# A change to a kernel

A Trainium2 kernel in raw Bass. Each change is traced through the code before it is run; then its result is given, and at the end why.

## The inputs

From the reference program:

~~~python
kernel_name = 'mk_flamingo_gated_d4_seqx_r8_f85d6c'
~~~

The reference program's inputs, by name, type and shape:

~~~text
x: float32 [128, 64, 128]
ctx_1024: float32 [128, 64, 128]
g_xattn: float32 [4]
g_ffn: float32 [4]
L0_xattn_gamma_x: float32 [128]
L0_xattn_beta_x: float32 [128]
L0_xattn_gamma_l: float32 [128]
L0_xattn_beta_l: float32 [128]
L0_xattn_Wq: float32 [128, 512]
L0_xattn_Wkv: float32 [128, 1024]
L0_xattn_Wo: float32 [512, 128]
L0_ffn_gate_w: float32 [8, 128]
L0_ffn_We: float32 [8, 128, 128]
L1_xattn_ln1_g: float32 [128]
L1_xattn_ln1_b: float32 [128]
L1_xattn_ln2_g: float32 [128]
L1_xattn_ln2_b: float32 [128]
L1_xattn_Wq: float32 [128, 128]
L1_xattn_Wk: float32 [128, 128]
L1_xattn_Wv: float32 [128, 128]
L1_xattn_Wfc: float32 [128, 128]
L1_ffn_W_fc: float32 [512, 128]
L1_ffn_W_proj: float32 [128, 512]
L2_xattn_Wk: float32 [128, 128]
L2_xattn_Wv: float32 [128, 128]
L2_xattn_bv: float32 [128]
L2_xattn_Wq: float32 [128, 128]
L2_xattn_bq: float32 [128]
L2_xattn_Wo: float32 [128, 128]
L2_xattn_bo: float32 [128]
L2_ffn_Wr: float32 [128, 8]
L2_ffn_br: float32 [8]
L2_ffn_W1: float32 [8, 128, 192]
L2_ffn_b1: float32 [8, 192]
L2_ffn_W2: float32 [8, 192, 128]
L2_ffn_b2: float32 [8, 128]
L3_xattn_WQ: float32 [128, 128]
L3_xattn_WK: float32 [128, 128]
L3_xattn_WV: float32 [128, 128]
L3_ffn_w_gate: float32 [384, 128]
L3_ffn_w_up: float32 [384, 128]
L3_ffn_w_down: float32 [128, 384]
~~~

## The kernel

This version passes the check below. Parts that the changes do not touch are left out, as marked.

~~~python
from contextlib import ExitStack
import concourse.bass as bass
from concourse import mybir
ALU = mybir.AluOpType
ACT = mybir.ActivationFunctionType
AX = mybir.AxisListType
F32 = mybir.dt.float32
I16 = mybir.dt.int16
U16 = mybir.dt.uint16
U32 = mybir.dt.uint32
P = 128
SEQ = 64
D = 128
PAIR = P // SEQ
EPS = 1e-5
EXPERTS = 8
GROUP = 4
GCOLS = GROUP * P
# ... lines 19 to 37 left out
        self.idx, self.par = idx, par
# ... lines 39 to 43 left out
    def __init__(self, sem, per=1, base=0):
        self.sem, self.per, self.base = sem, per, base
# ... lines 46 to 52 left out
    def at(self, t):
        return self.sems[t.par]
# ... lines 55 to 57 left out
        for sem in self.sems:
# ... lines 59 to 62 left out
class Kit:
    def __init__(self, nc, ctx, args, out):
# ... lines 65 to 69 left out
        self.arena = self.sb("arena", [P, 30720])
        self.taken, self.fronts, self.sems, self.counted = 0, {}, {}, {}
        self.ident = self.konst[:, C_IDENT:C_IDENT + P]
# ... lines 73 to 80 left out
        self.z1T_dram = nc.dram_tensor("z1T_scratch", [self.T, P, P], F32, kind="Internal").ap()
# ... lines 82 to 84 left out
    def sem(self, name):
        return self.ctx.enter_context(self.nc.semaphore(name))
# ... lines 87 to 91 left out
        sem, base = self.shared_sem(name)
# ... lines 93 to 96 left out
    def transfers(self, n, name, per=1):
        (even, base), (odd, _) = (self.shared_sem(name + side) for side in ("_even", "_odd"))
# ... lines 99 to 103 left out
    def take(self, cols):
        a = self.arena[:, self.taken:self.taken + cols]
        self.taken += cols
        assert self.taken <= 30720, self.taken
        return a
# ... lines 109 to 136 left out
def prepare(k):
    nc, a, ps = k.nc, k.a, k.psum
# ... lines 139 to 158 left out
    k.wr2, k.br2 = sb("wr2", [P, EXPERTS]), sb("br2", [P, EXPERTS])
    k.w1s, k.w1tail = sb("w1s", [P, EXPERTS, P]), sb("w1tail", [P, EXPERTS // 2, P])
    k.w2a, k.w2b = sb("w2a", [P, EXPERTS, D]), sb("w2b", [P, EXPERTS // 2, D])
    k.b1c, k.b2r = sb("b1c", [P, CHUNKS2]), sb("b2r", [EXPERTS, D])
# ... lines 163 to 172 left out
    loads = [
        (k.konst[:, :], a["shape_constants"]),
        (gates_raw[:, 0:4], a["g_xattn"].partition_broadcast(P)),
        (gates_raw[:, 4:8], a["g_ffn"].partition_broadcast(P)),
# ... lines 177 to 183 left out
        (k.wr2[:, :], a["L2_ffn_Wr"]), (k.br2[:, :], a["L2_ffn_br"].partition_broadcast(P)),
# ... lines 185 to 209 left out
    loads.append((k.b2r[:, :], a["L2_ffn_b2"]))
# ... lines 211 to 220 left out
    def scalar(act):
# ... lines 222 to 226 left out
        act.activation(k.spike_gate[:, :], k.gates[:, 5:6], ACT.Copy, scale=1.0 / SPIKE_STEPS).then_inc(gates_ready, 1)
        act.wait_ge(turned, 1)
        for dst, src in ((k.wfc1[:, :], ps[:, 0, :]), (k.wpr1[:, :, :].rearrange("p c d -> p (c d)"), ps[:, 1, :]),
                         (woT, ps[:, 2, 0:D]), (k.wg0[:, :], ps[:, 2, 2 * D:2 * D + EXPERTS]),
                         (k.b1c[:, :], ps[:, 2, 3 * D:3 * D + CHUNKS2])):
            act.activation(dst, src, ACT.Copy).then_inc(turned_sb, 1)
        act.wait_ge(gates_ready, 1)
        act.activation(k.B[1][:, :], ps[:, 2, D:2 * D], ACT.Copy, scale=k.gates[:, 3:4]).then_inc(turned_sb, 1)
        act.wait_ge(turned, 2)
        for i, w in enumerate((k.wup3, k.wgt3, k.wdn3)):
            act.activation(w[:, :, :].rearrange("p c d -> p (c d)"), ps[:, 3 + i, 0:3 * D], ACT.Copy).then_inc(turned_sb, 1)
        act.wait_ge(folded, 1)
        act.activation(k.A[0][:, :], ps[:, 6, 0:D], ACT.Copy).then_inc(folded_sb, 1)
        act.activation(k.A[1][:, :], ps[:, 6, D:2 * D], ACT.Copy).then_inc(folded_sb, 1)
        act.activation(k.bqk[:, :], ps[:, 6, 2 * D:2 * D + 1], ACT.Copy).then_inc(folded_sb, 1)
        act.wait_ge(folded, 2)
        act.activation(k.B[0][:, :], ps[:, 7, 0:D], ACT.Copy, scale=k.gates[:, 2:3]).then_inc(folded_sb, 1)
        act.activation(k.bout[:, :], ps[:, 7, D:2 * D], ACT.Copy, scale=k.gates[:, 2:3]).then_inc(folded_sb, 1)
# ... lines 245 to 263 left out
    def tensor(pe):
        all_loaded(pe)
        for c in range(4):
            pe.transpose(ps[:, 0, c * P:(c + 1) * P], fc_raw[:, c * D:(c + 1) * D], k.ident)
            pe.transpose(ps[:, 1, c * P:(c + 1) * P], pr_raw[:, c * P:(c + 1) * P], k.ident)
        pe.transpose(ps[:, 2, 0:D], w2_raw[:, 3 * D:4 * D], k.ident)
        pe.transpose(ps[:, 2, D:2 * D], w3_raw[:, 2 * D:3 * D], k.ident)
# ... lines 271 to 278 left out
        for w in range(3):
            for c in range(3):
                flat = q_deq[:, w].rearrange("p b i -> p (b i)")[:, c * P:(c + 1) * P]
                mm = pe.transpose(ps[:, 3 + w, c * P:(c + 1) * P], flat, k.ident)
# ... lines 283 to 298 left out
def attention0(k, no):
    nc, ps, T = k.nc, k.psum, k.T
# ... lines 301 to 303 left out
    two = lambda n: [k.take(n) for _ in range(2)]
    cin, zh = two(D), two(D)
    Z = [z.rearrange("p (b s i) -> p b s i", b=PAIR, s=2) for z in (k.take(2 * P) for _ in range(3))]
# ... lines 307 to 312 left out
    low, total, rec = (k.take(H0).rearrange("p (o c) -> p o c", o=2) for _ in range(3))
# ... lines 314 to 354 left out
    def tensor(pe):
        k.ready(pe)
        def body(at):
# ... lines 358 to 400 left out
            if t := at(2):
                pe.wait_ge(*f["xhat_ready"](t))
                pe.wait_ge(*s["zhat"](t))
                pe.transpose(ps[:, XT, 2 * P:3 * P], k.xh[:, t.par, :], k.ident)
                pe.transpose(ps[:, XT, 3 * P:4 * P], zh[t.par], k.ident).then_inc(f["xT_psum"].sem, 1)
# ... lines 406 to 410 left out
            if t := at(0):
                for b in range(PAIR):
# ... lines 413 to 419 left out
                    for c in range(HPAIRS):
                        mm = pe.transpose(ps[:, b, c * P:(c + 1) * P], prob[:, b, c * P:(c + 1) * P], k.ident)
# ... lines 422 to 489 left out
    def scalar(act):
# ... lines 491 to 497 left out
        def body(at):
            if t := at(1):
# ... lines 500 to 502 left out
                act.activation(kc, ps[:, 0, :], ACT.Copy).then_inc(s["kc"].sem, 1)
            if t := at(0):
                weights(t, 0)
            if t := at(-1):
                act.wait_ge(*s["av"](t))
                act.activation(oT, ps[:, AV, :], ACT.Copy).then_inc(s["ot_sb"].sem, 1)
            if t := at(0):
                weights(t, 1)
            if t := at(1):
                act.wait_ge(*s["q_psum"](t))
                act.activation(QT.rearrange("p c b i -> p (c b i)"), ps[:, 3, :], ACT.Copy, scale=HD0 ** -0.5)\
                    .then_inc(s["q_sb"].sem, 1)
                act.wait_ge(*s["k_psum"](t))
                act.activation(KT[:, :, 1], ps[:, 1, :].rearrange("p (c b i) -> p c b i", c=HPAIRS, b=PAIR),
                               ACT.Copy).then_inc(s["klat"].sem, 1)
            if t := at(0):
                for n in range(2):
                    act.wait_ge(*s["v_psum"](t, n + 1))
                    act.activation(V[:, n], ps[:, V0 + n, :], ACT.Copy).then_inc(s["v_sb"].sem, 1)
                    act.wait_ge(*s["pt_psum"](t, n + 1))
                    act.activation(probT[:, n].rearrange("p c n -> p (c n)"), ps[:, n, :], ACT.Copy)\
# ... lines 524 to 528 left out
class Route:
    OPS = 2 * GROUP + 3
    def __init__(self, k):
        self.k = k
        self.score = k.take(GROUP * EXPERTS).rearrange("p (j e) -> p j e", j=GROUP)
# ... lines 534 to 536 left out
        self.hit = [k.take(GROUP * EXPERTS).rearrange("p (j e) -> p j e", j=GROUP) for _ in range(2)]
        self.done = k.sig(k.T // GROUP, "routed", self.OPS)
    def run(self, dve, g):
        k, wide = self.k, [P, GROUP, EXPERTS]
        for j in range(GROUP):
            dve.max(self.best[:, j], self.score[:, j]).then_inc(self.done.sem, 1)
        dve.wait_ge(*self.done(g, GROUP))
        k.hold(dve)
        for j in range(GROUP):
            dve.max_index(self.where[:, j], self.best[:, j], self.score[:, j]).then_inc(self.done.sem, 1)
# ... lines 547 to 553 left out
def group_front(k, f, xTg, bank, twice=False):
# ... lines 555 to 581 left out
    def pe_part(pe, g):
# ... lines 583 to 585 left out
        for j in range(GROUP):
            mm = pe.transpose(k.psum[:, bank, j * P:(j + 1) * P], k.xh[:, j, :], k.ident)
        mm.then_inc(f["xT_psum"].sem, 1)
    def act_part(act, g):
        act.wait_ge(*f["xT_psum"](g))
        act.activation(xTg[g.par], k.psum[:, bank, :], ACT.Copy).then_inc(f["xT_sb"].sem, 1)
# ... lines 592 to 596 left out
class Combine:
    def __init__(self, k, f, experts, extra=False):
        self.k, self.f, self.experts, self.extra = k, f, experts, extra
        some = lambda slots, n: [k.take(n) for _ in range(slots)]
        self.scaled, self.pairs = some(2, 4 * D), some(2, 2 * D)
        self.rest, self.half = some(GROUP, D), some(2, D)
        self.s = k.sigs(k.T, dict(y_psum=1, scaled=4, summed=3 if extra else 2, acc=4))
    def scalar(self, act, g, j, coef, bank):
# ... lines 605 to 608 left out
        for i, e in enumerate(self.experts[1]):
            act.activation(self.scaled[t.par][:, i * D:(i + 1) * D], self.k.psum[:, bank, i * D:(i + 1) * D],
                           ACT.Copy, scale=coef[:, j, e:e + 1]).then_inc(s["scaled"].sem, 1)
    def gpsimd(self, pool, g, j, extra=None):
        s, t = self.s, sub(g, j)
        sc, pair, rest = self.scaled[t.par], self.pairs[t.par], self.rest[j]
        pool.wait_ge(*s["scaled"](t))
# ... lines 616 to 623 left out
    def vector(self, dve, g, j, coef, bank):
        s, t = self.s, sub(g, j)
        x, half = self.k.x[:, t.idx, :], self.half[t.par]
        def add(i, into, base):
            e = self.experts[0][i]
            return dve.scalar_tensor_tensor(out=into, in0=self.k.psum[:, bank, i * D:(i + 1) * D],
                                            scalar=coef[:, j, e:e + 1], in1=base, op0=ALU.mult, op1=ALU.add)
# ... lines 631 to 645 left out
def experts0(k, no):
    ps, G = k.psum, k.T // GROUP
# ... lines 648 to 650 left out
    xT = [k.take(GCOLS) for _ in range(LIVE)]
    xs = [v.rearrange("p (e n) -> p e n", e=EXPERTS) for v in (k.take(EXPERTS * GCOLS) for _ in range(2))]
    spread = [v.rearrange("p (j e n) -> p e j n", j=GROUP, e=EXPERTS)
              for v in (k.take(EXPERTS * GCOLS) for _ in range(2))]
# ... lines 655 to 659 left out
    coef = [k.take(GROUP * EXPERTS) for _ in range(2)]
    coefT = [k.take(P) for _ in range(2)]
    shift = k.take(GROUP)
    COLS = GROUP * EXPERTS
    XT, LOGITS, COEFT, OUT = 0, 1, 2, 3
    s = k.sigs(G, dict(shift=1, l_psum=1, l_sb=1, gap=1, share=2, part=1, coef=1, ct_psum=1, ct_sb=1, scaled=EXPERTS,
                       out_psum=1))
    coef_dram = k.nc.dram_tensor("coef0_scratch", [G, COLS, P], F32, kind="Internal").ap()
    coef_stored, coef_spread = k.transfers(G, "coef_stored"), k.transfers(G, "coef_spread")
    d_front, p_front, t_front, _ = group_front(k, f, None, XT)
    wide = [P, GROUP, EXPERTS]
    by_tile = lambda v: v.rearrange("p (j n) -> p j n", j=GROUP)
    def rows_of(g):
        return k.x[:, g.idx * GROUP:(g.idx + 1) * GROUP, :].rearrange("p j n -> p (j n)")
    def sync(sp):
        def body(at):
            if g := at(2):
                sp.wait_ge(*s["ct_sb"](g))
                sp.dma_start(coef_dram[g.idx], coefT[g.par][0:COLS, :]).then_inc(coef_stored.at(g), 16)
                sp.wait_ge(*coef_stored(g))
                if g.has(2):
                    sp.wait_ge(*s["scaled"](g.back(2)))
                sp.dma_start(spread[g.par].rearrange("p e j n -> p j e n"),
                             coef_dram[g.idx].rearrange("(j e) n -> j e n", j=GROUP).partition_broadcast(P))\
# ... lines 684 to 692 left out
    def tensor(pe):
        def outputs(g, j):
            if j == 0 and g.has(2):
                pe.wait_ge(*f["x_updated"](sub(g.back(2), GROUP - 1)))
            for n in range(EXPERTS):
                if j == 0:
                    pe.wait_ge(*s["scaled"](g, n + 1))
# ... lines 700 to 703 left out
        def body(at):
            if g := at(0):
                outputs(g, 0)
            if g := at(3):
# ... lines 708 to 710 left out
                for j in range(GROUP):
                    mm = pe.matmul(ps[:, LOGITS, j * EXPERTS:(j + 1) * EXPERTS], xT[g.idx % LIVE][:, j * P:(j + 1) * P],
                                   k.wg0[:, :], start=True, stop=True)
                mm.then_inc(s["l_psum"].sem, 1)
            if g := at(2):
                pe.wait_ge(*s["coef"](g))
                if g.has(1):
                    pe.wait_ge(*s["ct_sb"](g.back(1)))
                pe.transpose(ps[0:COLS, COEFT, 0:P], coef[g.par], k.ident).then_inc(s["ct_psum"].sem, 1)
# ... lines 720 to 722 left out
            if g := at(4):
# ... lines 724 to 726 left out
                for j in range(GROUP):
                    mm = pe.transpose(ps[:, XT, j * P:(j + 1) * P], k.xh[:, j, :], k.ident)
                mm.then_inc(f["xT_psum"].sem, 1)
        unrolled(G, 4, 0, body)
    def vector(dve):
        def top_two(g):
            dve.wait_ge(*s["l_psum"](g))
            if g.has(1):
                dve.wait_ge(*s["part"](g.back(1)))
            dve.tensor_copy(route.score, ps[:, LOGITS, 0:COLS].rearrange("p (j e) -> p j e", j=GROUP))\
# ... lines 737 to 741 left out
        def coefficients(g):
# ... lines 743 to 747 left out
            if g.has(2):
                dve.wait_ge(*s["ct_psum"](g.back(2)))
            dve.tensor_tensor(coef[g.par].rearrange("p (j e) -> p j e", j=GROUP), part[:, 0], part[:, 1], ALU.add)\
                .then_inc(s["coef"].sem, 1)
        def weigh(g, first, last):
# ... lines 753 to 757 left out
            for n in range(first, last):
                dve.tensor_tensor(by_tile(xs[g.par][:, n]), by_tile(xT[g.idx % LIVE]), spread[g.par][:, n], ALU.mult)\
                    .then_inc(s["scaled"].sem, 1)
        def body(at):
            old, nxt, far, new = at(-1), at(1), at(3), at(4)
# ... lines 763 to 771 left out
            if far:
                top_two(far)
# ... lines 774 to 779 left out
            if nxt:
                weigh(nxt, 0, 3)
            if far:
                coefficients(far)
            if nxt:
                weigh(nxt, 3, EXPERTS)
        unrolled(G, 4, 1, body)
    def scalar(act):
        def body(at):
# ... lines 789 to 794 left out
            if g := at(2):
                act.wait_ge(*s["ct_psum"](g))
                if g.has(2):
                    act.wait_ge(*coef_stored(g.back(2)))
                act.activation(coefT[g.par][0:COLS, :], ps[0:COLS, COEFT, 0:P], ACT.Copy).then_inc(s["ct_sb"].sem, 1)
            if g := at(4):
# ... lines 801 to 807 left out
                if g.has(LIVE):
                    act.wait_ge(*s["scaled"](g.back(LIVE)))
                act.activation(xT[g.idx % LIVE], ps[:, XT, :], ACT.Copy).then_inc(f["xT_sb"].sem, 1)
        unrolled(G, 4, 0, body)
    return dict(sync=sync, gpsimd=gpsimd, tensor=tensor, vector=vector, scalar=scalar)
def attention1(k, no):
    ps, T = k.psum, k.T
# ... lines 815 to 817 left out
    two = lambda n: [k.take(n) for _ in range(2)]
    HALF, ROWS = H1 // 2, 32
# ... lines 820 to 825 left out
    VB = [v.rearrange("p (b n h e) -> p b n h e", b=PAIR, h=2, e=NV)
          for v in (k.take(PAIR * H1 * NV) for _ in range(3))]
# ... lines 828 to 833 left out
    s = k.sigs(T, dict(
        zt=1, k_psum=1, vq_psum=1, k_sb=1, q_sb=1, km=1, vb=2, s_psum=1, smax=2, sshift=2, prob=2, pt_psum=2, pt_sb=2,
        av=1, recip=1, onorm=1, ot_psum=1, ot_sb=1, out_psum=1))
    preset = k.sem("A1_preset")
    PT, S = 2, 3
# ... lines 839 to 859 left out
    def tensor(pe):
        def weights_turned(t, n):
            pe.wait_ge(*s["prob"](t, n + 1))
            for c in range(4):
                mm = pe.transpose(ps[:, PT, c * P:(c + 1) * P],
                                  prob[t.par][:, n, 2 * c:2 * c + 2].rearrange("p h i -> p (h i)"), k.ident)
            mm.then_inc(s["pt_psum"].sem, 1)
        def body(at):
            if t := at(0):
# ... lines 869 to 872 left out
                for b in range(PAIR):
                    for r in range(4):
                        rows = slice(ROWS * r, ROWS * r + ROWS)
                        mm = pe.matmul(ps[64 * b:64 * b + 64, S + r, 0:QUARTER * SEQ],
                                       qT[t.par][rows, b * SEQ:(b + 1) * SEQ],
                                       KM[t.par][rows, b].rearrange("p h i -> p (h i)"), start=True, stop=True)
                mm.then_inc(s["s_psum"].sem, 1)
            if t := at(-2):
# ... lines 881 to 883 left out
                pe.transpose(ps[:, 0, 0:D], on, k.ident).then_inc(s["ot_psum"].sem, 1)
            if t := at(1):
# ... lines 886 to 888 left out
                pe.transpose(ps[:, 7, 3 * D:4 * D], k.xh[:, t.par, :], k.ident).then_inc(f["xT_psum"].sem, 1)
# ... lines 890 to 931 left out
    def vector(dve):
        def scores(n):
            return ps[:, S + 2 * n:S + 2 * n + 2, 0:QUARTER * SEQ].rearrange("p r (h i) -> p r h i", h=QUARTER)
        def maxima(t, n):
            dve.wait_ge(*s["s_psum"](t))
            dve.tensor_reduce(mx[:, n].rearrange("p (r h) -> p r h", r=2), scores(n), AX.X, ALU.max)\
                .then_inc(s["smax"].sem, 1)
        def shift(t, n):
            dve.wait_ge(*s["smax"](t, n + 1))
            dve.tensor_tensor(prob[t.par][:, n].rearrange("p (r h) i -> p r h i", r=2), scores(n),
# ... lines 942 to 979 left out
    def scalar(act):
# ... lines 981 to 985 left out
        def turned(t, n):
            act.wait_ge(*s["pt_psum"](t, n + 1))
            act.activation(probT[:, n], ps[:, PT, :], ACT.Copy).then_inc(s["pt_sb"].sem, 1)
        def body(at):
            if t := at(-2):
                act.wait_ge(*s["ot_psum"](t))
                act.activation(oT, ps[:, 0, 0:D], ACT.Copy).then_inc(s["ot_sb"].sem, 1)
# ... lines 993 to 1002 left out
            if t := at(2):
                act.wait_ge(*s["k_psum"](t))
                act.activation(kT[t.par], ps[:, 1, 3 * D:4 * D], ACT.Copy).then_inc(s["k_sb"].sem, 1)
            if t := at(1):
                act.activation(qT[t.par], ps[:, 1, 0:D], ACT.Copy).then_inc(s["q_sb"].sem, 1)
                for h in range(2):
                    rows = slice(64 * h, 64 * h + 64)
                    act.activation(VB[t.idx % 3][rows, :, :, h, 0:HD1],
                                   ps[rows, 1, D:3 * D].rearrange("p (b n h e) -> p b n h e", b=PAIR, h=2,
                                                                  e=HD1)[:, :, :, h],
                                   ACT.Copy).then_inc(s["vb"].sem, 1)
# ... lines 1014 to 1018 left out
def spike_thresholds():
    import numpy as np
    def count(bits):
        y = np.array([bits], np.int32).view(np.float32)
        mem, fired = np.zeros_like(y), 0
        for _ in range(SPIKE_STEPS):
# ... lines 1025 to 1027 left out
    at = lambda v: int(np.array([v], np.float32).view(np.int32)[0])
# ... lines 1029 to 1036 left out
def spiking1(k, no):
    ps, G = k.psum, k.T // GROUP
# ... lines 1039 to 1041 left out
    xTg = [k.take(GCOLS) for _ in range(2)]
    relu = k.take(NC * GCOLS).rearrange("p (c n) -> p c n", c=NC)
    sq = [v.rearrange("p (c n) -> p c n", c=NC) for v in (k.take(NC * GCOLS) for _ in range(2))]
    count = [k.take(GCOLS) for _ in range(2)]
    edges = spike_thresholds()
    s = k.sigs(G, dict(h_psum=NC, relu=NC, sq=NC, y_psum=1, count=SPIKE_STEPS))
    d_front, p_front, t_front, a_front = group_front(k, f, xTg, 0)
# ... lines 1049 to 1054 left out
    def tensor(pe):
        def body(at):
            if g := at(2):
                t_front(pe, g)
            if g := at(1):
                pe.wait_ge(*f["xT_sb"](g))
                for c in range(NC):
                    if g.has(1):
                        pe.wait_ge(*s["relu"](g.back(1), c + 1))
                    pe.matmul(ps[:, 1 + c, :], k.wfc1[:, c * P:(c + 1) * P], xTg[g.par], start=True, stop=True)\
# ... lines 1065 to 1130 left out
def context_attention(layer):
# ... lines 1132 to 1134 left out
    def stage(k, no):
        ps, G = k.psum, k.T // GROUP
        f = k.front(no)
        f.update(k.sigs(G, dict(xT_psum=1, xT_sb=1)))
        k.stage_memory()
        two = lambda n: [k.take(n) for _ in range(2)]
        by_tile = lambda v: v.rearrange("p (j n) -> p j n", j=GROUP)
        xh, xT, qT, pT = two(GCOLS), two(GCOLS), two(GCOLS), two(GCOLS)
        cT = two(GCOLS)
        VS = D + 1
        vb = [by_tile(k.take(GROUP * VS)) for _ in range(3)]
        prob = [by_tile(v) for v in two(GCOLS)]
        sm, shifted = by_tile(k.take(GROUP * SEQ)), [by_tile(v) for v in two(GROUP * SEQ)]
        xb = two(GCOLS)
        mx, rec = two(GROUP), k.take(GROUP)
        A, B = k.A[layer - 2], k.B[layer - 2]
        XT, Q, S, V, PT, OUT = 0, 1, 2, 3, 4, 5
        HALF = GROUP // 2
        names = dict(q_psum=1, q_sb=1, s_psum=1, smax=1, sshift=1, prob=PAIR, pt_psum=1, pt_sb=1, v_psum=1, v_sb=1,
# ... lines 1154 to 1159 left out
        d_front, p_front, _, _ = group_front(k, f, None, XT)
        def sync(sp):
            def body(at):
                if g := at(4):
# ... lines 1164 to 1166 left out
                    sp.dma_start(by_tile(cT[g.par]), ctxT_dram[g.idx]).then_inc(cT_loaded.at(g), 16)
            unrolled(G, 4, 0, body)
        def gpsimd(pool):
# ... lines 1170 to 1173 left out
            def body(at):
                if g := at(LEAD):
                    p_front(pool, g)
                if biased and (g := at(0)):
# ... lines 1178 to 1180 left out
                    pool.tensor_tensor(by_tile(xb[g.par]), k.x[:, g.idx * GROUP:(g.idx + 1) * GROUP, :],
# ... lines 1182 to 1184 left out
        def tensor(pe):
            pe.wait_ge(preset, 5)
            def body(at):
# ... lines 1188 to 1210 left out
                if g := at(4):
# ... lines 1212 to 1214 left out
                    for j in range(GROUP):
                        mm = pe.transpose(ps[:, XT, j * P:(j + 1) * P], xh[g.par][:, j * D:(j + 1) * D], k.ident)
                    mm.then_inc(f["xT_psum"].sem, 1)
                if g := at(1):
# ... lines 1219 to 1221 left out
                    for j in range(GROUP):
                        mm = pe.transpose(ps[:, PT, j * P:(j + 1) * P], prob[g.par][:, j], k.ident)
# ... lines 1224 to 1235 left out
        def vector(dve):
# ... lines 1237 to 1243 left out
                for j in range(GROUP):
                    if j % HALF == 0:
                        dve.wait_ge(*s["recip"](g, j // HALF + 1))
                        k.hold(dve)
                    x = k.x[:, g.idx * GROUP + j, :]
                    dve.scalar_tensor_tensor(out=x, in0=ps[:, OUT + j // HALF, j % HALF * VS:j % HALF * VS + D],
                                             scalar=rec[:, j:j + 1],
                                             in1=xb[g.par][:, j * D:(j + 1) * D] if biased else x,
                                             op0=ALU.mult, op1=ALU.add).then_inc(f["x_updated"].sem, 1)
            def softmax(g):
                dve.wait_ge(*s["s_psum"](g))
                src = by_tile(ps[:, S, 0:GROUP * SEQ])
                if masked:
                    dve.tensor_tensor(sm, src, k.konst[:, C_CAUSAL:C_CAUSAL + SEQ].unsqueeze(1)
                                      .broadcast_to([P, GROUP, SEQ]), ALU.mult).then_inc(s["masked"].sem, 1)
                    dve.wait_ge(*s["masked"](g))
                    src = sm
                dve.tensor_reduce(mx[g.par], src, AX.X, ALU.max).then_inc(s["smax"].sem, 1)
                dve.wait_ge(*s["smax"](g))
                if g.has(2):
                    dve.wait_ge(*s["prob"](g.back(2)))
                dve.tensor_tensor(shifted[g.par], src, mx[g.par].unsqueeze(2).broadcast_to([P, GROUP, SEQ]),
                                  ALU.subtract).then_inc(s["sshift"].sem, 1)
            def body(at):
                new, now, old = at(LEAD), at(2), at(-1)
                if new:
                    for j in range(GROUP):
                        d_front.stats(dve, new, j)
                    d_front.aggr(dve, new)
                if old:
                    update(old)
                if now:
                    softmax(now)
                if new:
                    if new.has(2):
                        dve.wait_ge(*f["xT_psum"](new.back(2)))
                    for j in range(GROUP):
                        tile_xhat(k, f, dve, sub(new, j), j, out=xh[new.par][:, j * D:(j + 1) * D])
            unrolled(G, LEAD, 1, body)
        def scalar(act):
            act.wait_ge(preset, 5)
            def body(at):
                if g := at(3):
                    act.wait_ge(*s["q_psum"](g))
                    if g.has(2):
                        act.wait_ge(*s["s_psum"](g.back(2)))
                    if biased:
                        act.activation(qT[g.par], ps[:, Q, :], ACT.Identity, bias=k.bqk[:, :])\
                            .then_inc(s["q_sb"].sem, 1)
                    else:
                        act.activation(qT[g.par], ps[:, Q, :], ACT.Copy).then_inc(s["q_sb"].sem, 1)
                if g := at(2):
                    act.wait_ge(*s["v_psum"](g))
                    if g.has(3):
                        act.wait_ge(*s["out_psum"](g.back(3)))
                    act.activation(vb[g.idx % 3][:, :, 0:D], by_tile(ps[:, V, :]), ACT.Copy).then_inc(s["v_sb"].sem, 1)
                if g := at(4):
                    act.wait_ge(*f["xT_psum"](g))
                    if g.has(2):
                        act.wait_ge(*s["q_psum"](g.back(2)))
                    act.activation(xT[g.par], ps[:, XT, :], ACT.Copy).then_inc(f["xT_sb"].sem, 1)
                if g := at(2):
                    act.wait_ge(*s["sshift"](g))
                    if g.has(2):
                        act.wait_ge(*s["pt_psum"](g.back(2)))
                    for b in range(PAIR):
                        rows = slice(64 * b, 64 * b + 64)
                        act.activation(prob[g.par][rows, :, b * SEQ:(b + 1) * SEQ], shifted[g.par][rows], ACT.Exp,
                                       scale=SCALE).then_inc(s["prob"].sem, 1)
                if g := at(1):
                    act.wait_ge(*s["pt_psum"](g))
                    if g.has(2):
                        act.wait_ge(*s["out_psum"](g.back(2)))
                    act.activation(pT[g.par], ps[:, PT, :], ACT.Copy).then_inc(s["pt_sb"].sem, 1)
            unrolled(G, 4, 0, body)
        return dict(sync=sync, gpsimd=gpsimd, tensor=tensor, vector=vector, scalar=scalar)
    return stage
def experts2(k, no):
    ps, G = k.psum, k.T // GROUP
    f = group_signals(k, no)
# ... lines 1324 to 1357 stand in the diff
        def body(at):
            if g := at(3):
                p_front(pool, g)
        steps(pool, G, 3, 0, body)
    def tensor(pe):
        def hidden(g, first):
            for c in range(first, first + 3):
                if c >= NHID:
                    pe.wait_ge(*s["h_sb"](g, c - NHID + 1))
                elif g.has(1):
                    pe.wait_ge(*s["h_sb"](g.back(1), CHUNKS2 - NHID + c + 1))
                w = k.w1s[:, c, 0:P] if c < EXPERTS else k.w1tail[:, c - EXPERTS, :]
                pe.matmul(ps[:, HID + c % NHID, :], w, xTg[g.par], start=True, stop=True).then_inc(s["h_psum"].sem, 1)
        def outputs(g, j):
            if j == 0 and g.has(2):
                pe.wait_ge(*f["x_updated"](sub(g.back(2), GROUP - 1)))
            for c in range(CHUNKS2):
                if j == 0:
                    pe.wait_ge(*s["scaled"](g, c + 1 if c < EXPERTS else EXPERTS + 2 * (c - EXPERTS + 1)))
                w = k.w2a[:, c, :] if c < EXPERTS else k.w2b[:, c - EXPERTS, :]
                mm = pe.matmul(ps[:, OUT + g.par, j * D:(j + 1) * D], hT[g.par][:, c, j * P:(j + 1) * P], w,
# ... lines 1379 to 1384 stand in the diff
                pe.wait_ge(*f["xT_sb"](far))
# ... lines 1386 to 1419 stand in the diff
            dve.wait_ge(*s["smax"](g))
            dve.tensor_tensor(shifted, score, smax.unsqueeze(2).broadcast_to(wide), ALU.subtract)\
                .then_inc(s["shifted"].sem, 1)
        def routing(g):
            dve.wait_ge(*s["expd"](g))
            dve.tensor_reduce(ssum, expd, AX.X, ALU.add).then_inc(s["ssum"].sem, 1)
            dve.wait_ge(*s["ssum"](g))
            dve.reciprocal(srec, ssum).then_inc(s["srec"].sem, 1)
            dve.wait_ge(*s["srec"](g))
            dve.tensor_tensor(route.score, expd, srec.unsqueeze(2).broadcast_to(wide), ALU.mult)\
                .then_inc(s["routing_prob"].sem, 1)
            dve.wait_ge(*s["routing_prob"](g))
            k.hold(dve)
            route.run(dve, g)
            dve.wait_ge(*route.done(g))
            dve.tensor_tensor(hits, route.hit[0], route.hit[1], ALU.add).then_inc(s["hits"].sem, 1)
            dve.wait_ge(*s["hits"](g))
            if g.has(1):
                dve.wait_ge(*s["ct_psum"](g.back(1)))
            dve.scalar_tensor_tensor(out=coef, in0=hits, scalar=k.gates[:, 6:7], in1=route.score,
                                     op0=ALU.mult, op1=ALU.mult).then_inc(s["coef"].sem, 1)
        def weigh(g, first):
            for c in range(first, first + 3):
                dve.wait_ge(*s["h_sb"](g, c + 1))
                if c < EXPERTS:
                    parts = [(slice(0, P), c)]
# ... lines 1446 to 1457 stand in the diff
                dve.tensor_tensor(rows_of(old), ps[:, OUT + old.par, :], rows_of(old), ALU.add)\
                    .then_inc(f["x_updated"].sem, GROUP)
            if new:
# ... lines 1461 to 1466 stand in the diff
            if new:
                for j in range(GROUP):
                    d_front.xhat(dve, new, j)
            if far:
                routing(far)
            if nxt:
                weigh(nxt, 3)
                weigh(nxt, 6)
            if far:
                dve.wait_ge(*s["b2_psum"](far))
                dve.tensor_tensor(rows_of(far), ps[:, LOGITS, :], rows_of(far), ALU.add).then_inc(s["b2_added"].sem, 1)
            if nxt:
                weigh(nxt, 9)
        steps(dve, G, 3, 1, body)
    def scalar(act):
        def hidden_out(g, first):
            for c in range(first, first + 3):
                act.wait_ge(*s["h_psum"](g, c + 1))
                act.activation(hT[g.par][:, c, :], ps[:, HID + c % NHID, :], ACT.Gelu, bias=k.b1c[:, c:c + 1])\
# ... lines 1486 to 1491 stand in the diff
                if far and q == 0:
                    act.wait_ge(*s["shifted"](far))
                    act.activation(expd, shifted, ACT.Exp).then_inc(s["expd"].sem, 1)
                if far and q == 2:
                    act.wait_ge(*s["ct_psum"](far))
# ... lines 1497 to 1503 stand in the diff
    return dict(sync=sync, gpsimd=gpsimd, tensor=tensor, vector=vector, scalar=scalar)
def quantised3(k, no):
    ps, T, G = k.psum, k.T, k.T // GROUP
    f = k.front(no)
    k.stage_memory()
    W = CHUNKS3 * GCOLS
    half = lambda n: k.take(n // 2).bitcast(I16)
    upq = half(G * W).rearrange("p (g n) -> p g n", g=G)
    turned = k.taken
    xdT = k.take(T * P).rearrange("p (g n) -> p g n", g=G)
    mark = k.taken
    xhs = k.take(T * P).rearrange("p (g n) -> p g n", g=G)
    k.taken = mark
    gq, sig, sigq = [half(W) for _ in range(2)], [k.take(W) for _ in range(2)], k.take(W // 2).bitcast(U16)
    gs = [k.take(W) for _ in range(2)]
    gin = [k.take(W)]
    k.taken = turned
    prod = [k.take(W) for _ in range(8)] + [k.arena[:, n * W:(n + 1) * W] for n in range(G - 9)] + [gin[0]]
    gin.append(k.take(W))
    gq2 = [half(W) for _ in range(2)]
    of, oq = [k.arena[:, (G - 9) * W:(G - 8) * W], gin[1]], gq2
    sb = k.sb
    xq, xd = sb("xq", [P, GCOLS], I16), sb("xd", [P, GCOLS])
    affine = sb("affine_of_norm", [P, 2, 2, GROUP])
    xmax, ugmax = sb("xmax", [P, G]), sb("ugmax", [P, 2, G, CHUNKS3])
    gsmax, omax = sb("gsmax", [P, G]), sb("omax", [P, G])
    local, wide = sb("local_max", [P, 2]), sb("wide_max", [2, P])
    top = sb("top_max", [2, 1])
    scale = {n: sb(f"scale_{n}", [P, w]) for n, w in dict(x=1, ug=2, gs=1, o=1).items()}
    inv = {n: sb(f"inv_{n}", [P, w]) for n, w in dict(x=1, ug=2, gs=1, o=1).items()}
    sprod, down = sb("scale_product", [P, 1]), sb("scale_down", [P, 1])
    gs_dram = k.nc.dram_tensor("gated_scratch", [G, P, W], F32, kind="Internal").ap()
    gs_stored, gs_loaded = k.transfers(G, "gated_stored"), k.transfers(G, "gated_loaded")
    s = k.sigs(G, dict(
        shift=2, xhs=GROUP, xmax=1, xq=1, xd=1, t_psum=1, xdT=1, p_psum=2 * CHUNKS3, pmax=2 * CHUNKS3, c_psum=2 * CHUNKS3, upq=CHUNKS3,
        gq=CHUNKS3, sig=1, sigq=1, gs=1, gsmax=1, gq2=1, prod=1, omax=1, oq=1, of=1, y_psum=1))
    SCALES = ("x", "ug", "gs", "o")
    found, spread = k.sem("Q3_scale_found"), k.sem("Q3_scale_spread")
    final = k.sem("Q3_final_scales")
    d_front, p_front, _, _ = group_front(k, f, None, 0)
    def scale_vector(dve, name, columns, factor):
        n, w = SCALES.index(name), scale[name].shape[1]
        dve.tensor_reduce(local[:, 0:w], columns, AX.X, ALU.max).then_inc(found, 1)
        dve.wait_ge(spread, 2 * n + 1)
        dve.tensor_reduce(top[0:w, :], ps[0:w, 7, 0:P], AX.X, ALU.max).then_inc(found, 1)
        dve.wait_ge(found, 5 * n + 2)
        dve.tensor_scalar(wide[0:w, :], k.konst[0:w, C_ONES:C_ONES + P], top[0:w, :], None, ALU.mult)\
            .then_inc(found, 1)
        dve.wait_ge(spread, 2 * n + 2)
        dve.tensor_scalar(scale[name][:, :], ps[:, 7, P:P + w], factor / QMAX_A, 1e-12, ALU.mult, ALU.max)\
            .then_inc(found, 1)
        dve.wait_ge(found, 5 * n + 4)
        dve.reciprocal(inv[name][:, :], scale[name][:, :]).then_inc(found, 1)
        dve.wait_ge(found, 5 * n + 5)
    def scale_tensor(pe, name):
        n, w = SCALES.index(name), scale[name].shape[1]
        pe.wait_ge(found, 5 * n + 1)
        pe.transpose(ps[0:w, 7, 0:P], local[:, 0:w], k.ident).then_inc(spread, 1)
        pe.wait_ge(found, 5 * n + 3)
        pe.matmul(ps[:, 7, P:P + w], wide[0:w, :], k.konst[0:w, C_IDENT:C_IDENT + w], start=True, stop=True)\
            .then_inc(spread, 1)
    def scale_known(eng, name):
        eng.wait_ge(found, 5 * SCALES.index(name) + 5)
    def sync(sp):
        def store(at):
            if g := at(0):
                sp.wait_ge(*s["gs"](g))
                sp.dma_start(gs_dram[g.idx], gs[g.par]).then_inc(gs_stored.at(g), 16)
        steps(sp, G, 0, 0, store)
        def load(at):
            if g := at(0):
                sp.wait_ge(*gs_stored(g))
                if not g.has(1):
                    sp.wait_ge(*s["gs"](g))
                elif not g.has(2):
                    gs_stored.wait_all(sp, G)
                    sp.wait_ge(*s["gsmax"].all(G))
                else:
                    sp.wait_ge(*s["gq2"](g.back(2)))
                sp.dma_start(gin[g.par], gs_dram[g.idx]).then_inc(gs_loaded.at(g), 16)
# ... lines 1584 to 1599 left out
    def tensor(pe):
        scale_tensor(pe, "x")
        def first(at):
# ... lines 1603 to 1607 left out
            if g := at(1):
# ... lines 1609 to 1611 left out
                for j in range(GROUP):
                    mm = pe.transpose(ps[:, 0, j * P:(j + 1) * P], xd[:, j * P:(j + 1) * P], k.ident)
# ... lines 1614 to 1626 left out
        def last(at):
            if g := at(0):
# ... lines 1629 to 1631 left out
                for j in range(GROUP):
                    for c in range(CHUNKS3):
                        mm = pe.matmul(ps[:, g.par, j * P:(j + 1) * P],
                                       of[g.par][:, c * GCOLS + j * P:c * GCOLS + (j + 1) * P], k.wdn3[:, c, :],
# ... lines 1636 to 1728 left out
    def scalar(act):
# ... lines 1730 to 1738 left out
        def first(at):
            if g := at(1):
                act.wait_ge(*s["t_psum"](g))
                k.hold(act)
                act.activation(xdT[:, g.idx, :], ps[:, 0, :], ACT.Copy).then_inc(s["xdT"].sem, 1)
        steps(act, G, 1, 0, first)
        scale_known(act, "ug")
        def second(at):
            if g := at(0):
                for c in range(CHUNKS3):
                    act.wait_ge(*s["c_psum"](g, c + 1))
                    k.hold(act)
                    act.activation(upq[:, g.idx, c * GCOLS:(c + 1) * GCOLS], ps[:, 1 + c, :], ACT.Copy,
# ... lines 1752 to 1754 left out
                for c in range(CHUNKS3):
                    act.wait_ge(*s["c_psum"](g, CHUNKS3 + c + 1))
                    act.activation(gq[g.par][:, c * GCOLS:(c + 1) * GCOLS], ps[:, 1 + CHUNKS3 + c, :], ACT.Copy,
# ... lines 1758 to 1764 left out
        def third(at):
            if g := at(0):
# ... lines 1767 to 1769 left out
                act.activation(gq2[g.par], gin[g.par], ACT.Copy, scale=inv["gs"][:, :])\
# ... lines 1771 to 1773 left out
        def last(at):
            if g := at(0):
                if g.has(2):
                    act.wait_ge(*s["of"](g.back(2)))
                act.activation(oq[g.par], prod[g.idx], ACT.Copy, scale=inv["o"][:, :]).then_inc(s["oq"].sem, 1)
# ... lines 1779 to 1781 left out
def flamingo(nc, args, out, last=8):
    with ExitStack() as ctx:
# ... lines 1784 to 1798 left out
        def _(sp):
# ... lines 1800 to 1808 left out
        def _(pool):
            run(pool, "gpsimd")
        @block.tensor
        def _(pe):
            run(pe, "tensor")
        @block.vector
        def _(dve):
            run(dve, "vector")
        @block.scalar
        def _(act):
            run(act, "scalar")
def shape_constants():
# ... lines 1821 to 1829 left out
    rows = np.arange(P)
    c[:, C_MASK4:C_MASK4 + 8] = (rows[:, None] // HD1) % 4 == np.arange(8)
    c[:, C_CAUSAL:C_CAUSAL + SEQ] = np.arange(SEQ) <= rows[:, None] % SEQ
# ... lines 1833 to 1835 left out
def kernel(**inputs):
# ... lines 1837 to 1842 left out
    for name, a in list(inputs.items()) + [("shape_constants", shape_constants()), ("ctx_turned", turned)]:
        a = np.ascontiguousarray(a)
        arrays[f"in_{name}"] = a
        args[name] = nc.dram_tensor(f"in_{name}", a.shape, mybir.dt.from_np(a.dtype), kind="ExternalInput").ap()
    out = nc.dram_tensor("out_x", inputs["x"].shape, F32, kind="ExternalOutput").ap()
# ... lines 1848 to 1850 left out
~~~

## The check

Each version is built for the chip and then run in the instruction-level simulator with its race detector on. The run must end, and the outputs must be finite and agree with the reference within bounds. A version can fail by a data race, a semaphore race, a deadlock, NaN or inf, wrong values, a read of memory that it has not written, or a refusal by the build. The simulator fills memory that was never written with NaN and refuses most reads of bytes that still belong to an earlier tile.

## Change 1, to the kernel above

~~~diff
--- before.py
+++ after.py
@@ -1324,34 +1324,45 @@
     k.stage_memory()
     xTg = [k.take(GCOLS) for _ in range(2)]
     hT = [v.rearrange("p (c n) -> p c n", c=CHUNKS2) for v in (k.take(CHUNKS2 * GCOLS) for _ in range(2))]
-    wide_coef = [v.rearrange("p (e n) -> p e n", e=EXPERTS) for v in (k.take(EXPERTS * GCOLS) for _ in range(2))]
+    wide_coef = [v.rearrange("p (j e n) -> p e j n", j=GROUP, e=EXPERTS) for v in (k.take(EXPERTS * GCOLS) for _ in range(2))]
     small = lambda: k.take(GROUP * EXPERTS).rearrange("p (j e) -> p j e", j=GROUP)
-    score, shifted, expd, hits, coef = small(), small(), small(), small(), small()
+    score, shifted, expd, hits = small(), small(), small(), small()
+    ROOM = P // GROUP
+    roomy = k.take(P)
+    coef = roomy.rearrange("p (j e) -> p j e", j=GROUP)[:, :, 0:EXPERTS]
+    wr_roomy = k.take(ROOM)
+    b2_blocks = k.take(GCOLS)
+    logitsT = k.take(P)
     route = Route(k)
     smax, ssum, srec = k.take(GROUP), k.take(GROUP), k.take(GROUP)
-    coefT = k.take(GCOLS)
+    coefT = k.take(P)
     HALF = P // 2
     SCALED = 2 * EXPERTS
     XT, LOGITS, COEFT, HID, NHID, OUT = 0, 1, 2, 3, 3, 6
     s = k.sigs(G, dict(
-        l_psum=1, score=1, smax=1, shifted=1, expd=1, ssum=1, srec=1, routing_prob=1, hits=1, coef=1, ct_psum=1,
+        lt_psum=1, lt_sb=1, l_psum=1, score=1, smax=1, shifted=1, expd=1, ssum=1, srec=1, routing_prob=1, hits=1, coef=1, ct_psum=1,
         ct_sb=1, b2_psum=1, b2_added=1, h_psum=CHUNKS2, h_sb=CHUNKS2, scaled=SCALED, out_psum=1))
-    coef_dram = k.nc.dram_tensor("coef_scratch", [G, EXPERTS, GCOLS], F32, kind="Internal").ap()
+    cleared, b2_loaded = k.sem("L2_cleared"), k.sem("L2_biases_loaded")
+    coef_dram = k.nc.dram_tensor("coef_scratch", [G, P, P], F32, kind="Internal").ap()
     coef_stored, coef_spread = k.transfers(G, "coef_stored"), k.transfers(G, "coef_spread")
     d_front, p_front, t_front, a_front = group_front(k, f, xTg, XT)
     wide = [P, GROUP, EXPERTS]
     def rows_of(g):
         return k.x[:, bass.ds(g.idx * GROUP, GROUP), :].rearrange("p j n -> p (j n)")
     def sync(sp):
+        sp.wait_ge(cleared, 3)
+        for j in range(GROUP):
+            sp.dma_start(b2_blocks[j * ROOM:j * ROOM + EXPERTS, j * D:(j + 1) * D], k.a["L2_ffn_b2"])\
+                .then_inc(b2_loaded, 16)
         def body(at):
             if g := at(2):
                 sp.wait_ge(*s["ct_sb"](g))
-                sp.dma_start(coef_dram[g.idx], coefT[0:EXPERTS, :]).then_inc(coef_stored.at(g), 16)
+                sp.dma_start(coef_dram[g.idx], coefT).then_inc(coef_stored.at(g), 16)
                 sp.wait_ge(*coef_stored(g))
                 if g.has(2):
                     sp.wait_ge(*s["scaled"](g.back(2)))
-                sp.dma_start(wide_coef[g.par].rearrange("p e n -> p (e n)"),
-                             coef_dram[g.idx].rearrange("e n -> (e n)").partition_broadcast(P))\
+                sp.dma_start(wide_coef[g.par].rearrange("p e j n -> p j e n"),
+                             coef_dram[g.idx].rearrange("(j e) n -> j e n", j=GROUP)[:, 0:EXPERTS].partition_broadcast(P))\
                     .then_inc(coef_spread.at(g), 16)
         steps(sp, G, 2, 0, body)
     def gpsimd(pool):
@@ -1379,6 +1390,11 @@
                                start=c == 0, stop=c == CHUNKS2 - 1)
             if j == GROUP - 1:
                 mm.then_inc(s["out_psum"].sem, 1)
+        def logits_turned(g):
+            pe.wait_ge(*s["lt_sb"](g))
+            pe.transpose(ps[:, LOGITS, P:2 * P], logitsT, k.ident).then_inc(s["l_psum"].sem, 1)
+        pe.wait_ge(cleared, 3)
+        pe.wait_ge(b2_loaded, 16 * GROUP)
         def body(at):
             g, nxt, far = at(0), at(1), at(2)
             if far:
@@ -1386,34 +1402,38 @@
                 if far.has(1):
                     pe.wait_ge(*s["b2_added"](far.back(1)))
                 for j in range(GROUP):
-                    mm = pe.matmul(ps[:, LOGITS, j * EXPERTS:(j + 1) * EXPERTS], xTg[far.par][:, j * P:(j + 1) * P],
-                                   k.wr2[:, :], start=True, stop=True)
-                mm.then_inc(s["l_psum"].sem, 1)
+                    mm = pe.matmul(ps[j * ROOM:(j + 1) * ROOM, LOGITS, 0:P], wr_roomy, xTg[far.par][:, j * P:(j + 1) * P],
+                                   start=True, stop=True)
+                mm.then_inc(s["lt_psum"].sem, 1)
+                if not nxt:
+                    logits_turned(far)
             for q in range(GROUP):
                 if nxt:
                     hidden(nxt, 3 * q)
+                if far and nxt and q == 0:
+                    logits_turned(far)
                 if g:
                     outputs(g, q)
                 if far and q == 1:
                     pe.wait_ge(*s["coef"](far))
                     if far.has(1):
                         pe.wait_ge(*s["ct_sb"](far.back(1)))
-                    for j in range(GROUP):
-                        mm = pe.transpose(ps[0:EXPERTS, COEFT, j * P:(j + 1) * P], coef[:, j], k.ident)
-                    mm.then_inc(s["ct_psum"].sem, 1)
+                    pe.transpose(ps[:, COEFT, 0:P], roomy, k.ident).then_inc(s["ct_psum"].sem, 1)
                 if far and q == 2:
                     pe.wait_ge(*s["ct_sb"](far))
-                    for j in range(GROUP):
-                        mm = pe.matmul(ps[:, LOGITS, j * D:(j + 1) * D], coefT[0:EXPERTS, j * P:(j + 1) * P],
-                                       k.b2r[:, :], start=True, stop=True)
-                    mm.then_inc(s["b2_psum"].sem, 1)
+                    pe.matmul(ps[:, LOGITS, :], coefT, b2_blocks, start=True, stop=True).then_inc(s["b2_psum"].sem, 1)
             if at(3):
                 t_front(pe, at(3))
         steps(pe, G, 3, 0, body)
     def vector(dve):
+        dve.memset(roomy, 0.0).then_inc(cleared, 1)
+        dve.memset(b2_blocks, 0.0).then_inc(cleared, 1)
+        dve.memset(wr_roomy, 0.0)
+        dve.tensor_copy(wr_roomy[:, 0:EXPERTS], k.wr2[:, :]).then_inc(cleared, 1)
+        dve.wait_ge(cleared, 3)
         def scores(g):
             dve.wait_ge(*s["l_psum"](g))
-            dve.tensor_tensor(score, ps[:, LOGITS, 0:GROUP * EXPERTS].rearrange("p (j e) -> p j e", j=GROUP),
+            dve.tensor_tensor(score, ps[:, LOGITS, P:2 * P].rearrange("p (j e) -> p j e", j=GROUP)[:, :, 0:EXPERTS],
                               k.br2[:, :].unsqueeze(1).broadcast_to(wide), ALU.add).then_inc(s["score"].sem, 1)
             dve.wait_ge(*s["score"](g))
             dve.tensor_reduce(smax, score, AX.X, ALU.max).then_inc(s["smax"].sem, 1)
@@ -1446,12 +1466,10 @@
                 else:
                     parts = [(slice(h * HALF, h * HALF + HALF), 2 * (c - EXPERTS) + h) for h in range(2)]
                 for rows, e in parts:
-                    dve.tensor_tensor(hT[g.par][rows, c, :], hT[g.par][rows, c, :], wide_coef[g.par][rows, e, :],
-                                      ALU.mult).then_inc(s["scaled"].sem, 1)
+                    by_tile = hT[g.par][rows, c, :].rearrange("p (j n) -> p j n", j=GROUP)
+                    dve.tensor_tensor(by_tile, by_tile, wide_coef[g.par][rows, e], ALU.mult).then_inc(s["scaled"].sem, 1)
         def body(at):
             old, nxt, far, new = at(-1), at(1), at(2), at(3)
-            if far:
-                scores(far)
             if old:
                 dve.wait_ge(*s["out_psum"](old))
                 dve.wait_ge(*s["b2_added"](old))
@@ -1461,6 +1479,8 @@
                 for j in range(GROUP):
                     d_front.stats(dve, new, j)
                 d_front.aggr(dve, new)
+            if far:
+                scores(far)
             if nxt:
                 dve.wait_ge(*coef_spread(nxt))
                 weigh(nxt, 0)
@@ -1486,6 +1506,9 @@
                     .then_inc(s["h_sb"].sem, 1)
         def body(at):
             nxt, far = at(1), at(2)
+            if far:
+                act.wait_ge(*s["lt_psum"](far))
+                act.activation(logitsT, ps[:, LOGITS, 0:P], ACT.Copy).then_inc(s["lt_sb"].sem, 1)
             for q in range(GROUP):
                 if nxt:
                     hidden_out(nxt, 3 * q)
@@ -1497,7 +1520,7 @@
                     if far.has(1):
                         act.wait_ge(*coef_stored(far.back(1)))
                         act.wait_ge(*s["b2_psum"](far.back(1)))
-                    act.activation(coefT[0:EXPERTS, :], ps[0:EXPERTS, COEFT, :], ACT.Copy).then_inc(s["ct_sb"].sem, 1)
+                    act.activation(coefT, ps[:, COEFT, 0:P], ACT.Copy).then_inc(s["ct_sb"].sem, 1)
             if at(3):
                 a_front(act, at(3))
         steps(act, G, 3, 0, body)
~~~

### Trace

1. The hunks in order.
- `wide_coef` is viewed as `p e j n` over (j e n). `coef` becomes a strided window of `roomy` [128,128]. New arena tiles are `wr_roomy` [128,32], `b2_blocks` [128,512] and `logitsT` [128,128]; `coefT` shrinks to [128,128].
- New signals are `lt_psum`, `lt_sb`, `cleared` and `b2_loaded`; `coef_dram` becomes [G,128,128].
- sync waits for `cleared` 3 and loads four bias blocks. Its store and spread take the new layout.
- tensor gains `logits_turned` and the waits on `cleared` and `b2_loaded`. The logits go to four quadrants of LOGITS, one transpose feeds COEFT, and one matmul adds the biases.
- vector gains three memsets and a copy at the start. `scores` reads LOGITS 128:256 and moves after `aggr`. `weigh` uses [rows, j, n] operands.
- scalar copies the turned logits to `logitsT` and copies all of COEFT 0:128.

2. Logits layout. `ps[j * ROOM:(j + 1) * ROOM, LOGITS, 0:P]` has ROOM = 128/4 = 32, so outputs start at partitions 0, 32, 64 and 96. The Trainium skill's TensorE page names these as the allowed column-tile starts. The operands are K=128, M=32 and N=128. Row 32j+e holds the logit of expert e for the tokens of tile j. The transpose places it at [token, 32j+e], and `[:, :, 0:EXPERTS]` picks e in 0..7. The shapes and values agree.

3. Do the four `start=True` matmuls and the later transpose disturb each other in one bank? Each matmul clears the bits of its own quadrant, and none accumulates a second time. The transpose writes columns 128..255, after ACT has consumed 0..127. The clearing leaves data alone, so nothing is lost.

4. LOGITS ownership, group 1. PE waits `b2_added(far.back(1))` before writing. ACT waits `lt_psum` before reading. PE waits `lt_sb` before the transpose, and DVE waits `l_psum`. The bias matmul overwrites the bank only after `ct_sb(far)`, which follows `ct_psum`, then `coef`, then the whole score chain. DVE then waits `b2_psum`. The chain has one user of the bank at a time.

5. COEFT and the bias sum. `roomy` is transposed to [32j+e, token]. With `b2_blocks[32j+e, j*D+d] = b2[e,d]` and zeros elsewhere, `coefT` as lhsT gives, per token and tile j, the sum over e of coef times b2. N is 512, one bank. `roomy` columns 8..31 of each block are zero from the memset, and `b2_blocks` rows 8..31 are zero too, so no NaN enters the product. DVE overwrites `coef` only after `ct_psum(g.back(1))`. ACT overwrites `coefT` only after `coef_stored` and `b2_psum` of the previous group. These reuses are covered.

6. DRAM round trip. The store is 128x128 into 128x128. The read is [4,32,128] cut to [4,8,128] and broadcast to 128 partitions. The destination `p j e n` is the memory order of `wide_coef`. `wide_coef[rows, e]` is [rows,4,128], and `by_tile` is the same shape. The store is awaited on its full count before the spread, and `scaled(g.back(2))` guards the slot. The indices agree.

7. Bias load. Four DMAs each add 16 to `b2_loaded`, and PE waits for 16*4 = 64, the full sum, so no partial count can satisfy it. They begin after `cleared` 3, whose second increment is the memset of `b2_blocks`. `L2_ffn_b2` already fills `k.b2r` of [EXPERTS, D], so the 8 by 128 destinations match.

8. Can the new waits form a cycle? At step -2, far=0 and nxt is absent: PE computes the logits, `if not nxt` turns them at once, and ACT supplies `lt_sb` at the top of its body. At step -1, far=1 and nxt=0: PE issues `hidden(0,0)` before waiting `lt_sb`, while ACT serves `lt_psum` before `hidden_out`. A middle trip has the same order. DVE waits `out_psum(old)` from PE's previous trip, then `l_psum(far)`, which needs only PE's opening and ACT. `expd` needs `shifted`, which precedes `weigh(nxt, 0)`. On the last trips far is absent and all the new branches vanish. PE's entry wait on `b2_added(far-1)` comes from DVE's previous trip and depends only on PE and ACT work of that trip. No cycle appears.

9. `logitsT` reuse: ACT rewrites it after `lt_psum(far)`, incremented by a PE matmul issued after the previous transpose. The TensorE page states that matmuls complete in program order, and `b2_added` also separates the two groups. Closed.

10. Space: the net growth is 384 columns (128-32+32+512+128-384). It is small, and the assertion's total cannot be formed because parts of Route and the fronts are left out.

11. The start of vector. The four instructions are `dve.memset(roomy, 0.0).then_inc(cleared, 1)`, `dve.memset(b2_blocks, 0.0).then_inc(cleared, 1)`, `dve.memset(wr_roomy, 0.0)` with no increment, and `dve.tensor_copy(wr_roomy[:, 0:EXPERTS], k.wr2[:, :]).then_inc(cleared, 1)`. Four instructions give three increments, so the count 3 is reachable. What orders the copy after the third memset? Both write columns 0..7 of `wr_roomy` on all partitions, back to back. No wait stands between them, and the memset has no semaphore by which one could.

12. Does queue order settle it? The Trainium skill calls VectorE's queue strict FIFO, but its VectorE page warns that the flush after an op is a start-to-start gap and not a data-visibility fence. It measures stale reads across consecutive ops, and does not state that two overlapping writes are ordered. Nearby code waits even between adjacent VectorE ops (`smax`, `ssum`, `srec`, `hits`), although those are read-after-write pairs. The write-after-write pair rests on the FIFO alone.

13. Does the same omission reach PE? `wr_roomy` columns 8..31 are written by the memset only. PE reads all 32 columns as weights after `cleared` 3. None of those increments belongs to the memset, so the columns are ordered only if the copy's completion implies the memset's. If a detector counts only semaphore edges, this is a conflict on the first trip. On a FIFO model the values come out right.

14. Earlier users of the arena: the memsets open the stage before any stage-local wait. The printed end of `context_attention` has DVE waiting on `recip` and updating x, while its `out_psum` wait and the stage runner are left out; no finding is drawn. `k.wr2` is read by DVE after stages whose PE chains began with `all_loaded`, so its load is ordered.

15. Weighing. Layout, banks, semaphore counts, the DRAM trip and progress all close. The open place is `dve.memset(wr_roomy, 0.0)`: its overlap with the following copy has no semaphore edge. The outcome depends on whether the detector grants VectorE in-order completion. The likelier forecast is a reported data race there, at the start of the stage, with a real possibility that FIFO order is accepted and the version passes.

Verdict before the run: it fails with a data race (chance of passing: 44 in 100).

### Result

The version failed with a data race.

~~~text
RaceCondition: Single-core race (core 0)
WRITE(arena) without proper synchronization with prior op WRITE(arena) which is DVE instruction #3070, but this WRITE is only synchronized with DVE instructions through #3067.
Prior Instruction I-22435 : DVE Memset out=[dt.float32@arena_set+21760:[[30720, 128], [1, 32]]] mode=Const constant=0 
Current Instruction I-22436 : DVE TensorCopy out=[dt.float32@arena_set+21760:[[30720, 128], [1, 8]]] in=[dt.float32@wr2_set:[[8, 128], [1, 8]]]  update:S[L2_cleared]++1
~~~

## Trying a fix

Step 11 names the fault. I-22435 is `dve.memset(wr_roomy, 0.0)`, 32 columns at arena+21760; I-22436 is the copy into the first 8. The patch gives the memset an increment and the copy a wait on it.

~~~diff
--- before.py
+++ after.py
@@ -1351,5 +1351,5 @@
         return k.x[:, bass.ds(g.idx * GROUP, GROUP), :].rearrange("p j n -> p (j n)")
     def sync(sp):
-        sp.wait_ge(cleared, 3)
+        sp.wait_ge(cleared, 4)
         for j in range(GROUP):
             sp.dma_start(b2_blocks[j * ROOM:j * ROOM + EXPERTS, j * D:(j + 1) * D], k.a["L2_ffn_b2"])\
@@ -1394,5 +1394,5 @@
             pe.wait_ge(*s["lt_sb"](g))
             pe.transpose(ps[:, LOGITS, P:2 * P], logitsT, k.ident).then_inc(s["l_psum"].sem, 1)
-        pe.wait_ge(cleared, 3)
+        pe.wait_ge(cleared, 4)
         pe.wait_ge(b2_loaded, 16 * GROUP)
         def body(at):
@@ -1429,7 +1429,8 @@
         dve.memset(roomy, 0.0).then_inc(cleared, 1)
         dve.memset(b2_blocks, 0.0).then_inc(cleared, 1)
-        dve.memset(wr_roomy, 0.0)
+        dve.memset(wr_roomy, 0.0).then_inc(cleared, 1)
+        dve.wait_ge(cleared, 3)
         dve.tensor_copy(wr_roomy[:, 0:EXPERTS], k.wr2[:, :]).then_inc(cleared, 1)
-        dve.wait_ge(cleared, 3)
+        dve.wait_ge(cleared, 4)
         def scores(g):
             dve.wait_ge(*s["l_psum"](g))
~~~

Three memsets now give the three counts before the copy, and the copy gives the fourth. The copy waits for three and all users wait for four, so the overlap and PE's read of columns 8 to 31 both have edges. The count is reachable and no space is added. The remaining risk is a second fault behind this one, in the four-quadrant logits, the reused arena columns or the next stage; the traced chains there look closed. Chance of passing: 80 in 100.

The patched version passed the check.

The run confirms that the incremented memset and the wait before the copy remove the reported race; the patched version was not run on a chip. The patch cures the fault and keeps the whole change. Sync's raised count keeps the bias loads waiting for the copy, as the count of three did in change 1; they do not need that wait, and no run tested that hunk alone. Clearing only columns 8 to 31, with an increment and the later waits raised to four, would be another mend (not run).

## Why change 1 failed

The rule that decides the case comes from the message: adjacency on VectorE's queue does not order two overlapping writes; a wait or an explicit drain that covers the first must stand before the second. Before the change there was no pair to order: the logits matmuls read `k.wr2[:, :]` directly, and `vector` opened without a clear.

Whether a chip would be harmed is left open: the VectorE page's measurements of stale data are of a read after a write, this pair is a write after a write, and neither version was run on a chip.

The trace in hindsight. The forecast was right. Step 11 decided it, and step 12 refused to let FIFO close it. The result settles the doubt of step 15 for this pair: the detector does not grant queue order between these two VectorE writes. One side claim is false: step 8's "depends only on PE and ACT work of that trip". VectorE reaches `b2_added` after `dve.wait_ge(*coef_spread(nxt))`, which a DMA issued by sync satisfies. Step 13's second question, PE reading columns 8..31, is not reported by the message. Step 14 touched left-out lines and drew no finding. The net growth of 384 columns recounts correctly.

To carry over. When a change adds two overlapping writes on VectorE, such as a clear of a whole tile followed by a partial write, check that a wait whose count covers the first write stands before the second write, not after.
